# Audio encoder block: conv tokens, layer norms, attention, feed-forward

A Trainium2 kernel in raw Bass, and a series of changes to it. Each change is traced through the code, then its result is given.

The kernel runs five engine programs side by side, each looping over pairs of batch rows, with semaphores as the only order between them. DMAs bring in `x`; the gpsimd and vector engines form a three-tap convolution, the tensor engine projects it through `lin_c`, and layer-norm statistics come from the scalar and vector engines. For each batch row the tensor engine transposes the normalised tokens, forms scores in `bank_s0` or `bank_s1` and attends through `bank_at` and `bank_o`, while the scalar engine copies results out of PSUM and takes the exponentials and the vector engine adds the residual. Once, from batch row 0, the vector engine finds the query token with the least score sum in `sums_ps` and builds `keep`, which zeroes that token's attention output in every row. The feed-forward stage then runs in pairs with alternating buffers, and the results leave by DMA from `hb_all`.

## The inputs

The reference program's inputs, by name, type and shape:

~~~text
x: float32 [16, 64, 250]
L0_tok_conv_w: float32 [64, 1, 3]
L0_tok_conv_b: float32 [64]
L0_tok_lin_w: float32 [128, 64]
L0_tok_lin_b: float32 [128]
L0_tok_emb: float32 [64, 128]
L0_tok_ln_g: float32 [128]
L0_tok_ln_b: float32 [128]
L0_attn_kernel: float32 [3, 128, 128]
L0_ffn_W1: float32 [128, 128]
L0_ffn_b1: float32 [128]
L0_ffn_W2: float32 [128, 128]
L0_ffn_b2: float32 [128]
~~~

## The kernel

This version passes the check below.

~~~python
from contextlib import ExitStack
import concourse.bass as bass
from concourse import mybir
ALU = mybir.AluOpType
ACT = mybir.ActivationFunctionType
AX_X = mybir.AxisListType.X
F32 = mybir.dt.float32
BF16 = mybir.dt.bfloat16
EPS = 1e-5
SCORE_SCALE = 1.0 / 64 ** 0.5
def audio_tower(nc, x, tok_pack, weights, rows, out):
    NB, C, T = x.shape
    D = out.shape[2]
    H = T // 2
    NP = NB // 2
    DV = D + 1
    x_pairs = x.rearrange("(k h) c t -> k (h c) t", h=2)
    out_pairs = out.rearrange("(j b) (a p) d -> j p (b a) d", b=2, p=H)
    with ExitStack() as ctx:
        def sb(name, shape, dt=F32):
            return ctx.enter_context(nc.sbuf_tensor(name, shape, dt))
        def sem(name):
            return ctx.enter_context(nc.semaphore(name))
        def bank(name):
            return ctx.enter_context(nc.psum_tensor(name, [128, 512], F32))
        bank_x = [bank("bank_x0"), bank("bank_x1")]
        bank_np, bank_v, bank_s0, bank_s1, bank_at, bank_o = (
            bank("bank_" + n) for n in ("np", "v", "s0", "s1", "at", "o"))
        x_ps = [t[0:H, 0:2 * D].rearrange("p (a d) -> p a d", a=2) for t in bank_x]
        n1t_ps = bank_np[:, 0:T]
        p_ps = bank_np[:, 0:T]
        v_ps = bank_v[0:H, 0:2 * D].rearrange("p (a d) -> p a d", a=2)
        s_ps = [t[0:H, 0:2 * T].rearrange("p (a t) -> p a t", a=2) for t in (bank_s0, bank_s1)]
        at_ps = bank_at[0:H, 0:2 * T].rearrange("p (c s) -> p c s", c=2)
        o_ps = bank_o[0:H, 0:2 * (D + 2)].rearrange("p (a d) -> p a d", a=2)
        sums_ps = bank_v[0:H, 0:T]
        t2_ps = [t[:, 0:2 * T] for t in bank_x]
        f1_ps = [bank_s0[:, 0:2 * T], bank_v[:, 0:2 * T]]
        y_ps = [t[0:H, :].rearrange("p (n d) -> p n d", d=D) for t in (bank_np, bank_at)]
        y_last_ps = bank_x[0][0:H, :].rearrange("p (n d) -> p n d", d=D)
        tok_w = sb("tok_w", [128, 2 * D + 4])
        lin_t = tok_w[:, 0:D]
        emb_b = tok_w[:, D + 4:2 * D + 4]
        conv_b = tok_w[:, D + 3:D + 4]
        lin_c = sb("lin_c", [128, D])
        lin_mean = sb("lin_mean", [128, 1])
        emb_mean = sb("emb_mean", [128, 1])
        emb_c = sb("emb_c", [128, D])
        mean_w = sb("mean_w", [128, H])
        cb_all = sb("cb_all", [H, D])
        cb_rest = sb("cb_rest", [C + 1, D])
        cb_rest2 = sb("cb_rest2", [C + 1, D])
        cb_hi = sb("cb_hi", [C + 1, D], BF16)
        cb_mid = sb("cb_mid", [C + 1, D], BF16)
        cb_rows = sb("cb_rows", [C + 1, D], BF16)
        warm = sb("warm", [128, 64], BF16)
        ones_b = sb("ones_b", [C + 1, H], BF16)
        w_sb = sb("w_sb", [128, 5 * D + 1])
        wq_t, wk_t, w_v, w1_t, w2_t = (w_sb[:, n * D:(n + 1) * D] for n in range(5))
        b1_col = w_sb[:, 5 * D:5 * D + 1]
        qk_w = sb("qk_w", [128, D])
        rows_sb = sb("rows_sb", [H, 3 * D])
        gamma = rows_sb[:, 0:D]
        beta_4, b2_4 = (rows_sb[:, n * D:(n + 1) * D].unsqueeze(1).broadcast_to((H, 4, D)) for n in (1, 2))
        ident = sb("ident", [128, 128])
        neg_half = sb("neg_half", [H, 4])
        eps = sb("eps", [H, 4])
        neg_one = sb("neg_one", [H, 4])
        one = sb("one", [H, 4])
        token_row = sb("token_row", [H, T])
        token_col = sb("token_col", [H, 2])
        x_head = sb("x_head", [128, 4, T + 2])
        x_slot = sb("x_slot", [128, T + 2])
        tap0 = sb("tap0", [128, T])
        tap01 = sb("tap01", [128, T])
        xc = sb("xc", [128, T])
        x_first = [sb(f"x_first{p}", [H, 2, D]) for p in range(2)]
        squared = sb("squared", [H, 4, D])
        var_x = sb("var_x", [H, 4])
        var_x_eps = sb("var_x_eps", [H, 4])
        rstd_x = sb("rstd_x", [H, 4])
        scaled = sb("scaled", [H, 4, D])
        h_all = sb("h_all", [H, NB, 2 * D])
        h_pairs = h_all[:, :, :].rearrange("p (k b) d -> p k (b d)", b=2)
        h_tiles = h_all[:, :, :].rearrange("p (k b) (a d) -> p k (b a) d", b=2, a=2)
        hb_all = sb("hb_all", [H, NP, 4, D])
        bn1 = sb("bn1", [H, 4, 6])
        mv1 = sb("mv1", [H, 4, 2])
        var1_eps = sb("var1_eps", [H, 4])
        neg_mean1 = sb("neg_mean1", [H, 4])
        rstd1 = sb("rstd1", [H, 4])
        shift1 = sb("shift1", [H, 4])
        n1 = [sb(f"n1_{p}", [H, 2, D]) for p in range(2)]
        n1t = [sb(f"n1t{p}", [128, T]) for p in range(2)]
        pt = [sb(f"pt{p}", [128, T]) for p in range(2)]
        v_sb = [sb(f"v{p}", [H, 2, DV]) for p in range(2)]
        neg_max = [sb(f"neg_max{p}", [H, 2]) for p in range(2)]
        a_sb = [sb(f"a{p}", [H, 2, T]) for p in range(2)]
        at_sb = [sb(f"at{p}", [H, 2, T]) for p in range(2)]
        key_sum = sb("key_sum", [128, 1])
        least = sb("least", [H, 1])
        cand = sb("cand", [H, T])
        c0 = sb("c0", [H, 1])
        keep = sb("keep", [H, 2])
        rinv = sb("rinv", [H, 2])
        rinv_keep = sb("rinv_keep", [H, 2])
        bn2 = sb("bn2", [H, 4, 6])
        mv2 = sb("mv2", [H, 4, 2])
        var2_eps = sb("var2_eps", [H, 4])
        mean2 = sb("mean2", [H, NP, 4])
        rstd2 = sb("rstd2", [H, NP, 4])
        n2 = [sb(f"n2_{p}", [H, 4, D]) for p in range(2)]
        n2t = [sb(f"n2t{p}", [128, 2 * T]) for p in range(2)]
        g_sb = [sb(f"g{p}", [128, 2 * T]) for p in range(2)]
        landed_head = [sem(f"landed_x{k}") for k in range(4)]
        landed_x, landed_tok, landed_w, landed_rows, out_done = (
            sem(n) for n in ("landed_x", "landed_tok", "landed_w", "landed_rows", "out_done"))
        pads_zeroed, roots_consts, ident_zeroed, ident_ready, ones_ready, v_ones, iota_ready, tri_ready = (
            sem(n) for n in ("pads_zeroed", "roots_consts", "ident_zeroed", "ident_ready", "ones_ready",
                             "v_ones", "iota_ready", "tri_ready"))
        mean_w_ready, lin_centred, emb_centred, cb_mm, cb_ready, setup_step, qk_mm, qk_ready = (
            sem(n) for n in ("mean_w_ready", "lin_centred", "emb_centred", "cb_mm", "cb_ready", "setup_step",
                             "qk_mm", "qk_ready"))
        means_step, warm_ready, cb_all_ready, x_first_ready = (
            sem(n) for n in ("means_step", "warm_ready", "cb_all_ready", "x_first_ready"))
        tap0_ready, tap01_ready, conv_ready = (
            sem(n) for n in ("tap0_ready", "tap01_ready", "conv_ready"))
        xvar_ready, xvar_eps_ready, rstd_x_ready, x_scaled, h_ready = (
            sem(n) for n in ("xvar_ready", "xvar_eps_ready",
                             "rstd_x_ready", "x_scaled", "h_ready"))
        bn1_ready, stats1, eps1_ready, negm1_ready, rstd1_ready, shift1_ready, hb_ready = (
            sem(n) for n in ("bn1_ready", "stats1", "eps1_ready", "negm1_ready", "rstd1_ready",
                             "shift1_ready", "hb_ready"))
        stats2, eps2_ready, mean2_ready, rstd2_ready = (
            sem(n) for n in ("stats2", "eps2_ready", "mean2_ready", "rstd2_ready"))
        n2_ready, t2_mm, n2t_ready, f1_mm, gelu_ready, y_mm, y_ready = (
            sem(n) for n in ("n2_ready", "t2_mm", "n2t_ready", "f1_mm", "gelu_ready", "y_mm", "y_ready"))
        x_mm, n1_ready, n1t_mm, n1t_ready, p_mm, p_ready, v_mm, v_ready = (
            sem(n) for n in ("x_mm", "n1_ready", "n1t_mm", "n1t_ready", "p_mm", "p_ready", "v_mm", "v_ready"))
        s_mm, max_ready, exp_ready, at_mm, at_ready, o_mm, rinv_ready, keep_applied, resid_ready, bn2_ready = (
            sem(n) for n in ("s_mm", "max_ready", "exp_ready", "at_mm", "at_ready", "o_mm", "rinv_ready",
                             "keep_applied", "resid_ready", "bn2_ready"))
        sums_spread, sums_used, keep_ready = (
            sem(n) for n in ("sums_spread", "sums_used", "keep_ready"))
        def after(value, first):
            return not isinstance(value, int) or value >= first
        block = ctx.enter_context(nc.Block())
        @block.sync
        def _(sp):
            sp.dma_start(x_head[:, 0, 1:T + 1], x_pairs[0]).then_inc(landed_head[0], 16)
            sp.dma_start(x_head[:, 1, 1:T + 1], x_pairs[1]).then_inc(landed_head[1], 16)
            sp.dma_start(w_sb[:, :], weights).then_inc(landed_w, 16)
            sp.dma_start(x_head[:, 2, 1:T + 1], x_pairs[2]).then_inc(landed_head[2], 16)
            sp.dma_start(x_head[:, 3, 1:T + 1], x_pairs[3]).then_inc(landed_head[3], 16)
            sp.dma_start(x_slot[:, 1:T + 1], x_pairs[4]).then_inc(landed_x, 16)
            with sp.Fori(5, NP) as k:
                sp.wait_ge(conv_ready, k)
                sp.dma_start(x_slot[:, 1:T + 1], x_pairs[k]).then_inc(landed_x, 16)
            with sp.Fori(0, NP - 1) as j:
                sp.wait_ge(y_ready, 2 * j + 2)
                sp.dma_start(out_pairs[j], hb_all[:, j, :, :]).then_inc(out_done, 16)
            for b in (NB - 2, NB - 1):
                sp.wait_ge(y_ready, b + 1)
                tiles = slice(2 * (b % 2), 2 * (b % 2) + 2)
                sp.dma_start(out_pairs[NP - 1][:, tiles, :], hb_all[:, NP - 1, tiles, :]).then_inc(out_done, 16)
            sp.wait_ge(out_done, 16 * (NP + 1))
        @block.gpsimd
        def _(pool):
            def first_tap(src):
                pool.tensor_scalar(tap0[:, :], src[:, 0:T], tok_w[:, D:D + 1], conv_b,
                                   ALU.mult, ALU.add).then_inc(tap0_ready, 1)
            def root_x(pair, par=0, m=2):
                tiles, done = slice(2 * par, 2 * par + 2 * m), 2 * pair + par + m
                pool.wait_ge(xvar_ready, 2 * done)
                pool.tensor_tensor(var_x_eps[:, tiles], var_x[:, tiles], eps[:, tiles], ALU.add)\
                    .then_inc(xvar_eps_ready, m)
                pool.wait_ge(xvar_eps_ready, done)
                pool.tensor_tensor(rstd_x[:, tiles], var_x_eps[:, tiles], neg_half[:, tiles], ALU.pow)\
                    .then_inc(rstd_x_ready, m)
            def root_1(pair, par=0, m=2):
                tiles, done = slice(2 * par, 2 * par + 2 * m), 2 * pair + par + m
                pool.wait_ge(stats1, done)
                pool.tensor_tensor(var1_eps[:, tiles], mv1[:, tiles, 1], eps[:, tiles], ALU.add).then_inc(eps1_ready, m)
                if after(pair, 1):
                    pool.tensor_tensor(neg_mean1[:, tiles], mv1[:, tiles, 0], neg_one[:, tiles], ALU.mult)\
                        .then_inc(negm1_ready, m)
                pool.wait_ge(eps1_ready, done)
                if after(done, 3):
                    pool.wait_ge(n1_ready, done - 2)
                pool.tensor_tensor(rstd1[:, tiles], var1_eps[:, tiles], neg_half[:, tiles], ALU.pow)\
                    .then_inc(rstd1_ready, m)
                if after(pair, 1):
                    pool.wait_ge(negm1_ready, done - 2)
                    pool.wait_ge(rstd1_ready, done)
                    pool.tensor_tensor(shift1[:, tiles], neg_mean1[:, tiles], rstd1[:, tiles], ALU.mult)\
                        .then_inc(shift1_ready, m)
            def root_2(k):
                pool.wait_ge(stats2, k + 1)
                pool.tensor_tensor(var2_eps[:, :], mv2[:, :, 1], eps[:, :], ALU.add).then_inc(eps2_ready, 1)
                pool.tensor_tensor(mean2[:, k, :], mv2[:, :, 0], one[:, :], ALU.mult).then_inc(mean2_ready, 1)
                pool.wait_ge(eps2_ready, k + 1)
                pool.tensor_tensor(rstd2[:, k, :], var2_eps[:, :], neg_half[:, :], ALU.pow).then_inc(rstd2_ready, 1)
            def add_beta(k):
                pool.wait_ge(x_scaled, 2 * k + 2)
                pool.tensor_tensor(h_tiles[:, k, :, :], scaled[:, :, :], beta_4, ALU.add).then_inc(h_ready, 2)
            def add_b2(k):
                pool.wait_ge(resid_ready, 2 * k + 2)
                pool.tensor_tensor(hb_all[:, k, :, :], h_tiles[:, k, :, :], b2_4, ALU.add).then_inc(hb_ready, 1)
            pool.memset(x_head[:, :, 0:1], 0.0).then_inc(pads_zeroed, 1)
            pool.memset(x_head[:, :, T + 1:T + 2], 0.0).then_inc(pads_zeroed, 1)
            pool.memset(x_slot[:, 0:1], 0.0).then_inc(pads_zeroed, 1)
            pool.memset(x_slot[:, T + 1:T + 2], 0.0).then_inc(pads_zeroed, 1)
            pool.memset(neg_half[:, :], -0.5).then_inc(roots_consts, 1)
            pool.memset(eps[:, :], EPS).then_inc(roots_consts, 1)
            pool.memset(neg_one[:, :], -1.0).then_inc(roots_consts, 1)
            pool.memset(one[:, :], 1.0).then_inc(roots_consts, 1)
            pool.memset(ident[:, :], 0.0).then_inc(ident_zeroed, 1)
            for p in range(2):
                pool.memset(v_sb[p][:, :, D:DV], 1.0).then_inc(v_ones, 1)
            pool.wait_ge(ident_zeroed, 1)
            pool.affine_select(out=ident[:, :], in_=ident[:, :], compare_op=ALU.not_equal, fill=1.0,
                               base=0, pattern=[[-1, 128]], channel_multiplier=1).then_inc(ident_ready, 1)
            pool.wait_ge(pads_zeroed, 4)
            pool.wait_ge(landed_tok, 16)
            pool.wait_ge(landed_head[0], 16)
            first_tap(x_head[:, 0, :])
            pool.iota(token_row[:, :], pattern=[[-1, T]], base=T, channel_multiplier=0,
                      allow_small_or_imprecise_dtypes=True).then_inc(iota_ready, 1)
            pool.iota(token_col[:, :], pattern=[[-H, 2]], base=T, channel_multiplier=-1,
                      allow_small_or_imprecise_dtypes=True).then_inc(iota_ready, 1)
            pool.wait_ge(tap01_ready, 1)
            pool.wait_ge(landed_head[1], 16)
            first_tap(x_head[:, 1, :])
            pool.wait_ge(roots_consts, 4)
            root_x(0, 0, 1)
            root_x(0, 1, 1)
            root_1(0, 0, 1)
            root_x(1, 0, 1)
            root_1(0, 1, 1)
            pool.wait_ge(tap01_ready, 2)
            pool.wait_ge(landed_head[2], 16)
            first_tap(x_head[:, 2, :])
            root_x(1, 1, 1)
            root_1(1, 0, 1)
            pool.wait_ge(landed_head[3], 16)
            pool.wait_ge(tap01_ready, 3)
            first_tap(x_head[:, 3, :])
            root_1(1, 1, 1)
            root_x(2)
            pool.wait_ge(landed_rows, 16)
            add_beta(2)
            pool.wait_ge(landed_x, 16)
            pool.wait_ge(tap01_ready, 4)
            first_tap(x_slot)
            pool.wait_ge(landed_w, 16)
            for w in (w1_t, w2_t):
                pool.affine_select(out=w, in_=w, compare_op=ALU.is_ge, fill=0.0, base=0,
                                   pattern=[[1, D]], channel_multiplier=-1).then_inc(tri_ready, 1)
            with pool.Fori(1, NP - 4) as k:
                root_1(k + 1)
                root_x(k + 2)
                pool.wait_ge(landed_x, 16 * k + 16)
                pool.wait_ge(tap01_ready, k + 4)
                add_beta(k + 2)
                first_tap(x_slot)
                root_2(k - 1)
            for k in range(NP - 4, NP - 2):
                root_1(k + 1)
                root_x(k + 2)
                add_beta(k + 2)
                root_2(k - 1)
            root_1(NP - 1)
            root_2(NP - 3)
            add_b2(0)
            add_b2(1)
            root_2(NP - 2)
            add_b2(2)
            root_2(NP - 1)
            with pool.Fori(3, NP) as k:
                add_b2(k)
        @block.tensor
        def _(pe):
            def turn_n1(b, par):
                pe.wait_ge(n1_ready, b + 1)
                for a in range(2):
                    last = nc.tensor.transpose(n1t_ps[:, a * H:(a + 1) * H], n1[par][:, a, :], ident[0:H, 0:H])
                last.then_inc(n1t_mm, 1)
            def queries(b, par):
                pe.wait_ge(n1t_ready, b + 1)
                nc.tensor.matmul(p_ps, qk_w[:, :], n1t[par][:, :], start=True, stop=True).then_inc(p_mm, 1)
            def values(b, par):
                for a in range(2):
                    last = nc.tensor.matmul(v_ps[:, a, :], n1t[par][:, a * H:(a + 1) * H], w_v,
                                            start=True, stop=True)
                last.then_inc(v_mm, 1)
            def scores(b, par):
                pe.wait_ge(p_ready, b + 1)
                for a in range(2):
                    last = nc.tensor.matmul(s_ps[par][:, a, :], pt[par][:, a * H:(a + 1) * H], n1t[par][:, :],
                                            start=True, stop=True)
                last.then_inc(s_mm, 1)
            def turn_a(b, par):
                pe.wait_ge(exp_ready, b + 1)
                for a in range(2):
                    for c in range(2):
                        last = nc.tensor.transpose(at_ps[:, c, a * H:(a + 1) * H],
                                                   a_sb[par][:, a, c * H:(c + 1) * H], ident[0:H, 0:H])
                last.then_inc(at_mm, 1)
            def attend(b, par):
                pe.wait_ge(at_ready, b + 1)
                if after(b, 1):
                    pe.wait_ge(resid_ready, b)
                for a in range(2):
                    for c in range(2):
                        last = nc.tensor.matmul(o_ps[:, a, 0:DV], at_sb[par][:, c, a * H:(a + 1) * H],
                                                v_sb[par][:, c, :], start=(c == 0), stop=(c == 1))
                last.then_inc(o_mm, 1)
            def project(pair):
                pe.wait_ge(conv_ready, pair + 1)
                for a in range(2):
                    for par in range(2):
                        half = slice(par * C, (par + 1) * C)
                        nc.tensor.matmul(x_ps[par][:, a, :], xc[half, a * H:(a + 1) * H], lin_c[half, :],
                                         start=True, stop=False)
                    for par in range(2):
                        last = nc.tensor.matmul(x_ps[par][:, a, :], ones_b[:, 0:H], cb_rows[:, :],
                                                start=False, stop=True)
                        if a == 1:
                            last.then_inc(x_mm, 1)
            def keep_warm(count):
                for _ in range(count):
                    nc.tensor.matmul(bank_o[0:64, :], warm[:, :], warm[:, :].unsqueeze(1).broadcast_to((128, 8, 64)),
                                     start=True, stop=True)
            pe.wait_ge(warm_ready, 1)
            keep_warm(9)
            pe.wait_ge(ones_ready, 1)
            pe.wait_ge(mean_w_ready, 2)
            pe.wait_ge(emb_centred, 1)
            nc.tensor.matmul(bank_s0[0:H, 0:D], mean_w[:, :], emb_c[:, :], start=True, stop=True)\
                .then_inc(cb_mm, 1)
            keep_warm(1)
            pe.wait_ge(lin_centred, 1)
            pe.wait_ge(conv_ready, 1)
            for par in range(2):
                half = slice(par * C, (par + 1) * C)
                for a in range(2):
                    last = nc.tensor.matmul(x_ps[par][:, a, :], xc[half, a * H:(a + 1) * H], lin_c[half, :],
                                            start=True, stop=True)
                last.then_inc(x_mm, 1)
            pe.wait_ge(landed_w, 16)
            nc.tensor.matmul(bank_v[:, 0:D], wq_t, wk_t, start=True, stop=True).then_inc(qk_mm, 1)
            keep_warm(5)
            pe.wait_ge(cb_ready, 3)
            pe.wait_ge(x_first_ready, 2)
            project(1)
            keep_warm(9)
            pe.wait_ge(ident_ready, 1)
            turn_n1(0, 0)
            pe.wait_ge(qk_ready, 1)
            queries(0, 0)
            values(0, 0)
            scores(0, 0)
            turn_n1(1, 1)
            queries(1, 1)
            values(1, 1)
            pe.wait_ge(x_scaled, 4)
            project(2)
            turn_a(0, 0)
            scores(1, 1)
            turn_n1(2, 0)
            pe.wait_ge(v_ready, 2)
            pe.wait_ge(n1t_ready, 1)
            nc.tensor.matmul(sums_ps, key_sum[:, :].broadcast_to((128, H)), pt[0][:, :], start=True, stop=True).then_inc(sums_spread, 1)
            pe.wait_ge(v_ones, 2)
            attend(0, 0)
            pe.wait_ge(sums_used, 1)
            with pe.Fori(1, NP - 2) as k:
                queries(2 * k, 0)
                values(2 * k, 0)
                pe.wait_ge(x_scaled, 2 * k + 4)
                project(k + 2)
                turn_a(2 * k - 1, 1)
                scores(2 * k, 0)
                turn_n1(2 * k + 1, 1)
                attend(2 * k - 1, 1)
                queries(2 * k + 1, 1)
                values(2 * k + 1, 1)
                turn_a(2 * k, 0)
                scores(2 * k + 1, 1)
                turn_n1(2 * k + 2, 0)
                attend(2 * k, 0)
            for b in range(NB - 4, NB - 1):
                queries(b, b % 2)
                values(b, b % 2)
                turn_a(b - 1, 1 - b % 2)
                scores(b, b % 2)
                turn_n1(b + 1, 1 - b % 2)
                attend(b - 1, 1 - b % 2)
            def turn_n2(j, par):
                pe.wait_ge(n2_ready, j + 1)
                if after(j, 2):
                    pe.wait_ge(n2t_ready, j - 1)
                for n in range(4):
                    last = nc.tensor.transpose(t2_ps[par][:, n * H:(n + 1) * H], n2[par][:, n, :], ident[0:H, 0:H])
                last.then_inc(t2_mm, 1)
            def up(j, par):
                pe.wait_ge(n2t_ready, j + 1)
                if after(j, 2):
                    pe.wait_ge(gelu_ready, j - 1)
                nc.tensor.matmul(f1_ps[par], w1_t, n2t[par][:, :], start=True, stop=True).then_inc(f1_mm, 1)
            def down(j, par, banks=None):
                pe.wait_ge(gelu_ready, j + 1)
                if after(j, 2):
                    pe.wait_ge(y_ready, 2 * j - 2)
                for n in range(4):
                    bank = banks[n // 2] if banks else y_ps[par]
                    last = nc.tensor.matmul(bank[:, n, :], g_sb[par][:, n * H:(n + 1) * H], w2_t,
                                            start=True, stop=True)
                    if n % 2:
                        last.then_inc(y_mm, 1)
            queries(NB - 1, 1)
            values(NB - 1, 1)
            turn_n2(0, 0)
            turn_a(NB - 2, 0)
            scores(NB - 1, 1)
            turn_n2(1, 1)
            attend(NB - 2, 0)
            pe.wait_ge(tri_ready, 2)
            up(0, 0)
            turn_a(NB - 1, 1)
            up(1, 1)
            attend(NB - 1, 1)
            turn_n2(2, 0)
            down(0, 0)
            turn_n2(3, 1)
            up(2, 0)
            down(1, 1)
            with pe.Fori(1, NP // 2 - 1) as m:
                turn_n2(2 * m + 2, 0)
                up(2 * m + 1, 1)
                down(2 * m, 0)
                turn_n2(2 * m + 3, 1)
                up(2 * m + 2, 0)
                down(2 * m + 1, 1)
            up(NP - 1, 1)
            down(NP - 2, 0)
            down(NP - 1, 1, (y_ps[1], y_last_ps))
        @block.scalar
        def _(act):
            act.dma_start(tok_w[:, :], tok_pack).then_inc(landed_tok, 16)
            act.dma_start(rows_sb[:, :], rows.broadcast_to((H, 3 * D))).then_inc(landed_rows, 16)
            def squares(n, src=x_ps):
                nc.scalar.activation(squared[:, n, :], src[n // 2][:, n % 2, :], ACT.Square, scale=float(D) ** -0.5,
                                     accum_out=var_x[:, n:n + 1]).then_inc(xvar_ready, 1)
            def normalize_1(pair, par):
                act.wait_ge(shift1_ready, 2 * pair - 1 + par)
                for a in range(2):
                    n = 2 * par + a
                    last = nc.scalar.activation(n1[par][:, a, :], h_pairs[:, pair, n * D:(n + 1) * D], ACT.Identity,
                                                bias=shift1[:, n:n + 1], scale=rstd1[:, n:n + 1])
                last.then_inc(n1_ready, 1)
            def out_n1t(b, par):
                act.wait_ge(n1t_mm, b + 1)
                nc.scalar.activation(n1t[par][:, :], n1t_ps, ACT.Copy).then_inc(n1t_ready, 1)
            def out_p(b, par):
                act.wait_ge(p_mm, b + 1)
                nc.scalar.activation(pt[par][:, :], p_ps, ACT.Copy).then_inc(p_ready, 1)
            def out_v(b, par):
                act.wait_ge(v_mm, b + 1)
                nc.scalar.activation(v_sb[par][:, :, 0:D], v_ps, ACT.Copy).then_inc(v_ready, 1)
            def exps(b, par):
                act.wait_ge(max_ready, b + 1)
                for a in range(2):
                    last = nc.scalar.activation(a_sb[par][:, a, :], s_ps[par][:, a, :], ACT.Exp,
                                                bias=neg_max[par][:, a:a + 1])
                last.then_inc(exp_ready, 1)
            def out_at(b, par):
                act.wait_ge(at_mm, b + 1)
                nc.scalar.activation(at_sb[par][:, :, :], at_ps, ACT.Copy).then_inc(at_ready, 1)
            def step(k, xs=True):
                normalize_1(k, 1)
                out_p(2 * k, 0)
                out_v(2 * k, 0)
                if xs:
                    act.wait_ge(x_mm, 2 * k + 6)
                    squares(0)
                    squares(1)
                out_at(2 * k - 1, 1)
                if xs:
                    squares(2)
                    squares(3)
                out_n1t(2 * k + 1, 1)
                exps(2 * k, 0)
                out_p(2 * k + 1, 1)
                normalize_1(k + 1, 0)
                out_at(2 * k, 0)
                out_v(2 * k + 1, 1)
                out_n1t(2 * k + 2, 0)
                exps(2 * k + 1, 1)
            def head_squares(b, par):
                act.wait_ge(x_mm, b + 1)
                act.wait_ge(xvar_eps_ready, b - 1)
                squares(2 * par)
                squares(2 * par + 1)
            for n in range(4):
                act.wait_ge(x_first_ready, n // 2 + 1)
                squares(n, x_first)
            act.wait_ge(qk_mm, 1)
            nc.scalar.activation(qk_w[:, :], bank_v[:, 0:D], ACT.Copy, scale=SCORE_SCALE).then_inc(qk_ready, 1)
            head_squares(2, 0)
            head_squares(3, 1)
            act.wait_ge(n1t_mm, 1)
            nc.scalar.activation(n1t[0][:, :], n1t_ps, ACT.Identity, accum_out=key_sum[:, :]).then_inc(n1t_ready, 1)
            out_p(0, 0)
            out_v(0, 0)
            out_n1t(1, 1)
            out_p(1, 1)
            exps(0, 0)
            out_v(1, 1)
            normalize_1(1, 0)
            act.wait_ge(x_mm, 6)
            squares(0)
            squares(1)
            out_at(0, 0)
            squares(2)
            squares(3)
            out_n1t(2, 0)
            exps(1, 1)
            with act.Fori(1, NP - 2) as k:
                step(k)
            step(NP - 2, xs=False)
            def out_n2t(j, par):
                act.wait_ge(t2_mm, j + 1)
                if after(j, 2):
                    act.wait_ge(f1_mm, j - 1)
                nc.scalar.activation(n2t[par][:, :], t2_ps[par], ACT.Copy).then_inc(n2t_ready, 1)
            def gelu(j, par):
                act.wait_ge(f1_mm, j + 1)
                nc.scalar.activation(g_sb[par][:, :], f1_ps[par], ACT.Gelu, bias=b1_col).then_inc(gelu_ready, 1)
            normalize_1(NP - 1, 1)
            out_p(NB - 2, 0)
            out_v(NB - 2, 0)
            out_at(NB - 3, 1)
            out_n1t(NB - 1, 1)
            exps(NB - 2, 0)
            out_p(NB - 1, 1)
            out_v(NB - 1, 1)
            out_n2t(0, 0)
            out_at(NB - 2, 0)
            out_n2t(1, 1)
            exps(NB - 1, 1)
            out_at(NB - 1, 1)
            gelu(0, 0)
            with act.Fori(1, NP // 2) as m:
                for par in (1, 0):
                    out_n2t(2 * m + 1 - par, 1 - par)
                    gelu(2 * m - par, par)
            gelu(NP - 1, 1)
        @block.vector
        def _(dve):
            steps = [0]
            def chain(ins):
                steps[0] += 1
                ins.then_inc(setup_step, 1)
                dve.wait_ge(setup_step, steps[0])
            def second_tap(k, src):
                if isinstance(k, int) and k >= 1:
                    dve.wait_ge(conv_ready, k)
                dve.wait_ge(tap0_ready, k + 1)
                nc.vector.scalar_tensor_tensor(tap01[:, :], src[:, 1:T + 1], tok_w[:, D + 1:D + 2], tap0[:, :],
                                               ALU.mult, ALU.add).then_inc(tap01_ready, 1)
            def third_tap(k, src):
                dve.wait_ge(tap01_ready, k + 1)
                if after(k, 1):
                    dve.wait_ge(x_mm, 2 * k)
                nc.vector.scalar_tensor_tensor(xc[:, :], src[:, 2:T + 2], tok_w[:, D + 2:D + 3], tap01[:, :],
                                               ALU.mult, ALU.add).then_inc(conv_ready, 1)
            def scale_x(pair, par=0, m=2, src=x_ps):
                done = 2 * pair + par + m
                dve.wait_ge(rstd_x_ready, done)
                for n in range(2 * par, 2 * par + 2 * m):
                    last = nc.vector.scalar_tensor_tensor(scaled[:, n, :], src[n // 2][:, n % 2, :], rstd_x[:, n:n + 1],
                                                          gamma, ALU.mult, ALU.mult)
                last.then_inc(x_scaled, m)
            def stats_1(pair, par=0, m=2):
                dve.wait_ge(h_ready, 2 * pair + par + m)
                for n in range(2 * par, 2 * par + 2 * m):
                    last = nc.vector.bn_stats(bn1[:, n, :], h_pairs[:, pair, n * D:(n + 1) * D])
                last.then_inc(bn1_ready, m)
            def aggregate_1(par=0, m=2):
                for n in range(2 * par, 2 * par + 2 * m):
                    last = nc.vector.bn_aggr(mv1[:, n, :], bn1[:, n, :])
                last.then_inc(stats1, m)
            def head_h(pair, par, src):
                scale_x(pair, par, 1, src)
                dve.wait_ge(x_scaled, 2 * pair + par + 1)
                nc.vector.tensor_tensor(h_tiles[:, pair, 2 * par:2 * par + 2, :], scaled[:, 2 * par:2 * par + 2, :],
                                        beta_4[:, 0:2, :], ALU.add).then_inc(h_ready, 1)
            def head_stats(pair, par):
                b = 2 * pair + par
                stats_1(pair, par, 1)
                dve.wait_ge(bn1_ready, b + 1)
                if b >= 2:
                    dve.wait_ge(rstd1_ready, b - 1)
                    dve.wait_ge(n1_ready, b - 1)
                aggregate_1(par, 1)
            def head_n1(par):
                dve.wait_ge(rstd1_ready, par + 1)
                for n in (2 * par, 2 * par + 1):
                    last = nc.vector.tensor_scalar(n1[par][:, n % 2, :], h_tiles[:, 0, n, :], mv1[:, n, 0:1],
                                                   rstd1[:, n:n + 1], ALU.subtract, ALU.mult)
                last.then_inc(n1_ready, 1)
            def row_max(b, par):
                dve.wait_ge(s_mm, b + 1)
                nc.vector.tensor_reduce(neg_max[par][:, :], s_ps[par], AX_X, ALU.max, negate=True).then_inc(max_ready, 1)
            def residual(b):
                dve.wait_ge(o_mm, b + 1)
                nc.vector.reciprocal(rinv[:, :], o_ps[:, :, D]).then_inc(rinv_ready, 1)
                dve.wait_ge(rinv_ready, b + 1)
                nc.vector.tensor_tensor(rinv_keep[:, :], rinv[:, :], keep[:, :], ALU.mult).then_inc(keep_applied, 1)
                dve.wait_ge(keep_applied, b + 1)
                for a in range(2):
                    h = h_all[:, b, a * D:(a + 1) * D]
                    last = nc.vector.scalar_tensor_tensor(h, o_ps[:, a, 0:D], rinv_keep[:, a:a + 1], h,
                                                          ALU.mult, ALU.add)
                last.then_inc(resid_ready, 1)
            def stats_2(k, par):
                dve.wait_ge(resid_ready, 2 * k + 1 + par)
                for n in (2 * par, 2 * par + 1):
                    last = nc.vector.bn_stats(bn2[:, n, :], h_pairs[:, k, n * D:(n + 1) * D])
                last.then_inc(bn2_ready, 1)
            def aggregate_2():
                for n in range(4):
                    last = nc.vector.bn_aggr(mv2[:, n, :], bn2[:, n, :])
                last.then_inc(stats2, 1)
            nc.vector.memset(warm[:, :], 1.0).then_inc(warm_ready, 1)
            nc.vector.memset(mean_w[0:C, :], 1.0 / C).then_inc(mean_w_ready, 1)
            nc.vector.memset(mean_w[C:, :], 1.0).then_inc(mean_w_ready, 1)
            nc.vector.memset(ones_b[:, :], 1.0).then_inc(ones_ready, 1)
            chain(nc.vector.memset(cb_rows[:, :], 0.0))
            dve.wait_ge(landed_tok, 16)
            nc.vector.tensor_reduce(lin_mean[:, :], lin_t, AX_X, ALU.add).then_inc(means_step, 1)
            nc.vector.tensor_reduce(emb_mean[:, :], emb_b, AX_X, ALU.add).then_inc(means_step, 1)
            dve.wait_ge(means_step, 2)
            nc.vector.tensor_scalar(lin_mean[:, :], lin_mean[:, :], 1.0 / D, None, ALU.mult).then_inc(means_step, 1)
            nc.vector.tensor_scalar(emb_mean[:, :], emb_mean[:, :], 1.0 / D, None, ALU.mult).then_inc(means_step, 1)
            dve.wait_ge(means_step, 4)
            nc.vector.tensor_scalar(emb_c[:, :], emb_b, emb_mean[:, :], None, ALU.subtract)\
                .then_inc(emb_centred, 1)
            second_tap(0, x_head[:, 0, :])
            nc.vector.tensor_scalar(lin_c[:, :], lin_t, lin_mean[:, :], None, ALU.subtract).then_inc(lin_centred, 1)
            third_tap(0, x_head[:, 0, :])
            dve.wait_ge(cb_mm, 1)
            cb_ps = bank_s0[0:C + 1, 0:D]
            nc.vector.tensor_copy(cb_all[:, :], bank_s0[0:H, 0:D]).then_inc(cb_all_ready, 1)
            chain(nc.vector.tensor_copy(cb_hi[:, :], cb_ps))
            chain(nc.vector.tensor_tensor(cb_rest[:, :], cb_ps, cb_hi[:, :], ALU.subtract))
            dve.wait_ge(cb_all_ready, 1)
            for par in range(2):
                dve.wait_ge(x_mm, par + 1)
                nc.vector.tensor_tensor(x_first[par][:, :, :], x_ps[par], cb_all[:, :].unsqueeze(1).broadcast_to((H, 2, D)),
                                        ALU.add).then_inc(x_first_ready, 1)
            chain(nc.vector.tensor_copy(cb_mid[:, :], cb_rest[:, :]))
            chain(nc.vector.tensor_tensor(cb_rest2[:, :], cb_rest[:, :], cb_mid[:, :], ALU.subtract))
            nc.vector.tensor_copy(cb_rows[0:1, :], cb_hi[0:1, :]).then_inc(cb_ready, 1)
            nc.vector.tensor_copy(cb_rows[32:33, :], cb_mid[32:33, :]).then_inc(cb_ready, 1)
            nc.vector.tensor_copy(cb_rows[64:65, :], cb_rest2[64:65, :]).then_inc(cb_ready, 1)
            second_tap(1, x_head[:, 1, :])
            third_tap(1, x_head[:, 1, :])
            dve.wait_ge(landed_rows, 16)
            head_h(0, 0, x_first)
            head_stats(0, 0)
            head_h(0, 1, x_first)
            head_n1(0)
            head_stats(0, 1)
            head_h(1, 0, x_ps)
            head_n1(1)
            head_stats(1, 0)
            second_tap(2, x_head[:, 2, :])
            row_max(0, 0)
            third_tap(2, x_head[:, 2, :])
            head_h(1, 1, x_ps)
            head_stats(1, 1)
            second_tap(3, x_head[:, 3, :])
            row_max(1, 1)
            dve.wait_ge(sums_spread, 1)
            chain(nc.vector.tensor_reduce(least[:, :], sums_ps, AX_X, ALU.min))
            dve.wait_ge(iota_ready, 2)
            nc.vector.scalar_tensor_tensor(cand[:, :], sums_ps, least[:, :], token_row[:, :],
                                           ALU.is_le, ALU.mult).then_inc(sums_used, 1)
            third_tap(3, x_head[:, 3, :])
            scale_x(2)
            dve.wait_ge(sums_used, 1)
            chain(nc.vector.tensor_reduce(c0[:, :], cand[:, :], AX_X, ALU.max))
            nc.vector.tensor_scalar(keep[:, :], token_col[:, :], c0[:, :], None, ALU.not_equal).then_inc(keep_ready, 1)
            def from_scores(k):
                stats_2(k - 1, 0)
                residual(2 * k - 1)
                stats_2(k - 1, 1)
                scale_x(k + 2)
                dve.wait_ge(bn2_ready, 2 * k)
                row_max(2 * k + 1, 1)
                aggregate_2()
            dve.wait_ge(keep_ready, 1)
            residual(0)
            stats_1(2)
            dve.wait_ge(bn1_ready, 6)
            dve.wait_ge(shift1_ready, 2)
            aggregate_1()
            row_max(2, 0)
            second_tap(4, x_slot)
            third_tap(4, x_slot)
            from_scores(1)
            with dve.Fori(2, NP - 3) as k:
                residual(2 * k - 2)
                stats_1(k + 1)
                dve.wait_ge(bn1_ready, 2 * k + 4)
                second_tap(k + 3, x_slot)
                aggregate_1()
                third_tap(k + 3, x_slot)
                row_max(2 * k, 0)
                from_scores(k)
            def finish(j, y, first=0, m=2):
                tiles = slice(2 * first, 2 * first + 2 * m)
                dve.wait_ge(hb_ready, j + 1)
                dve.wait_ge(y_mm, 2 * j + first + m)
                nc.vector.tensor_tensor(hb_all[:, j, tiles, :], y[:, tiles, :], hb_all[:, j, tiles, :],
                                        ALU.add).then_inc(y_ready, m)
            def normalize_2(j, par):
                dve.wait_ge(mean2_ready, j + 1)
                dve.wait_ge(rstd2_ready, j + 1)
                if after(j, 2):
                    dve.wait_ge(t2_mm, j - 1)
                for n in range(4):
                    last = nc.vector.tensor_scalar(n2[par][:, n, :], h_pairs[:, j, n * D:(n + 1) * D],
                                                   mean2[:, j, n:n + 1], rstd2[:, j, n:n + 1],
                                                   ALU.subtract, ALU.mult)
                last.then_inc(n2_ready, 1)
            for k in range(NP - 3, NP):
                residual(2 * k - 2)
                if k < NP - 1:
                    stats_1(k + 1)
                    dve.wait_ge(bn1_ready, 2 * k + 4)
                    aggregate_1()
                else:
                    normalize_2(1, 1)
                row_max(2 * k, 0)
                stats_2(k - 1, 0)
                residual(2 * k - 1)
                if k < NP - 2:
                    scale_x(k + 2)
                elif k < NP - 1:
                    normalize_2(0, 0)
                row_max(2 * k + 1, 1)
                stats_2(k - 1, 1)
                dve.wait_ge(bn2_ready, 2 * k)
                dve.wait_ge(rstd2_ready, k - 1)
                aggregate_2()
            residual(NB - 2)
            stats_2(NP - 1, 0)
            normalize_2(2, 0)
            normalize_2(3, 1)
            residual(NB - 1)
            stats_2(NP - 1, 1)
            dve.wait_ge(bn2_ready, NB)
            dve.wait_ge(rstd2_ready, NP - 1)
            aggregate_2()
            for j in range(4, NP):
                normalize_2(j, j % 2)
                finish(j - 4, y_ps[j % 2])
            for j in range(NP - 4, NP - 1):
                finish(j, y_ps[j % 2])
            finish(NP - 1, y_ps[1], 0, 1)
            finish(NP - 1, y_last_ps, 1, 1)
def kernel(x, L0_tok_conv_w, L0_tok_conv_b, L0_tok_lin_w, L0_tok_lin_b, L0_tok_emb, L0_tok_ln_g, L0_tok_ln_b,
           L0_attn_kernel, L0_ffn_W1, L0_ffn_b1, L0_ffn_W2, L0_ffn_b2):
    import numpy as np
    import concourse.bacc as bacc
    from concourse.bass_utils import run_bass_kernel_spmd
    tok = np.concatenate([L0_tok_lin_w.T, L0_tok_conv_w[:, 0, :], L0_tok_conv_b[:, None]], axis=1)
    emb = np.concatenate([L0_tok_emb, L0_tok_lin_b[None, :],
                          np.zeros((2 * tok.shape[0] - L0_tok_emb.shape[0] - 1, L0_tok_emb.shape[1]), L0_tok_emb.dtype)])
    arrays = {
        "x_dram": np.ascontiguousarray(x),
        "tok_dram": np.ascontiguousarray(np.concatenate([np.concatenate([tok, tok], axis=0), emb], axis=1)),
        "weights_dram": np.ascontiguousarray(np.concatenate(
            [L0_attn_kernel[0].T, L0_attn_kernel[1].T, L0_attn_kernel[2], L0_ffn_W1.T, L0_ffn_W2.T,
             L0_ffn_b1[:, None]], axis=1)),
        "rows_dram": np.ascontiguousarray(np.concatenate([L0_tok_ln_g, L0_tok_ln_b, L0_ffn_b2])[None, :]),
    }
    nc = bacc.Bacc("TRN2", target_bir_lowering=False, num_devices=1)
    args = [nc.dram_tensor(n, a.shape, mybir.dt.from_np(a.dtype), kind="ExternalInput").ap()
            for n, a in arrays.items()]
    out_shape = (x.shape[0], x.shape[2], L0_tok_lin_w.shape[0])
    args.append(nc.dram_tensor("out_dram", out_shape, F32, kind="ExternalOutput").ap())
    audio_tower(nc, *args)
    r = run_bass_kernel_spmd(nc, [arrays], core_ids=[0])
    return r.results[0]["out_dram"]
~~~

## The check

Each version is built for the chip and then run in the instruction-level simulator with its race detector on. The run must end, and the outputs must be finite and agree with the reference within bounds. A version can fail by a data race (a PSUM bank conflict among them), a semaphore race, a deadlock, NaN or inf, wrong values, a read of memory that it has not written, or a refusal by the build. The simulator fills memory that was never written with NaN and refuses most reads of bytes that still belong to an earlier tile.

## Change 1, to the kernel above

~~~diff
--- before.py
+++ after.py
@@ -14,6 +14,7 @@
     H = T // 2
     NP = NB // 2
     DV = D + 1
+    BIG = float(4 * T)
     x_pairs = x.rearrange("(k h) c t -> k (h c) t", h=2)
     out_pairs = out.rearrange("(j b) (a p) d -> j p (b a) d", b=2, p=H)
     with ExitStack() as ctx:
@@ -62,6 +63,7 @@
         rows_sb = sb("rows_sb", [H, 3 * D])
         gamma = rows_sb[:, 0:D]
         beta_4, b2_4 = (rows_sb[:, n * D:(n + 1) * D].unsqueeze(1).broadcast_to((H, 4, D)) for n in (1, 2))
+        ones_f = sb("ones_f", [H, H])
         ident = sb("ident", [128, 128])
         neg_half = sb("neg_half", [H, 4])
         eps = sb("eps", [H, 4])
@@ -97,8 +99,10 @@
         neg_max = [sb(f"neg_max{p}", [H, 2]) for p in range(2)]
         a_sb = [sb(f"a{p}", [H, 2, T]) for p in range(2)]
         at_sb = [sb(f"at{p}", [H, 2, T]) for p in range(2)]
-        key_sum = sb("key_sum", [128, 1])
+        row_sum = sb("row_sum", [H, 2])
+        sum_diag = sb("sum_diag", [H, T])
         least = sb("least", [H, 1])
+        cand0 = sb("cand0", [H, T])
         cand = sb("cand", [H, T])
         c0 = sb("c0", [H, 1])
         keep = sb("keep", [H, 2])
@@ -140,8 +144,8 @@
         s_mm, max_ready, exp_ready, at_mm, at_ready, o_mm, rinv_ready, keep_applied, resid_ready, bn2_ready = (
             sem(n) for n in ("s_mm", "max_ready", "exp_ready", "at_mm", "at_ready", "o_mm", "rinv_ready",
                              "keep_applied", "resid_ready", "bn2_ready"))
-        sums_spread, sums_used, keep_ready = (
-            sem(n) for n in ("sums_spread", "sums_used", "keep_ready"))
+        sums_diagonal, sums_spread, sums_used, keep_ready = (
+            sem(n) for n in ("sums_diagonal", "sums_spread", "sums_used", "keep_ready"))
         def after(value, first):
             return not isinstance(value, int) or value >= first
         block = ctx.enter_context(nc.Block())
@@ -333,7 +337,7 @@
                                      start=True, stop=True)
             pe.wait_ge(warm_ready, 1)
             keep_warm(9)
-            pe.wait_ge(ones_ready, 1)
+            pe.wait_ge(ones_ready, 2)
             pe.wait_ge(mean_w_ready, 2)
             pe.wait_ge(emb_centred, 1)
             nc.tensor.matmul(bank_s0[0:H, 0:D], mean_w[:, :], emb_c[:, :], start=True, stop=True)\
@@ -369,8 +373,8 @@
             scores(1, 1)
             turn_n1(2, 0)
             pe.wait_ge(v_ready, 2)
-            pe.wait_ge(n1t_ready, 1)
-            nc.tensor.matmul(sums_ps, key_sum[:, :].broadcast_to((128, H)), pt[0][:, :], start=True, stop=True).then_inc(sums_spread, 1)
+            pe.wait_ge(sums_diagonal, 1)
+            nc.tensor.matmul(sums_ps, ones_f[:, :], sum_diag[:, :], start=True, stop=True).then_inc(sums_spread, 1)
             pe.wait_ge(v_ones, 2)
             attend(0, 0)
             pe.wait_ge(sums_used, 1)
@@ -509,8 +513,7 @@
             nc.scalar.activation(qk_w[:, :], bank_v[:, 0:D], ACT.Copy, scale=SCORE_SCALE).then_inc(qk_ready, 1)
             head_squares(2, 0)
             head_squares(3, 1)
-            act.wait_ge(n1t_mm, 1)
-            nc.scalar.activation(n1t[0][:, :], n1t_ps, ACT.Identity, accum_out=key_sum[:, :]).then_inc(n1t_ready, 1)
+            out_n1t(0, 0)
             out_p(0, 0)
             out_v(0, 0)
             out_n1t(1, 1)
@@ -637,6 +640,7 @@
             nc.vector.memset(mean_w[0:C, :], 1.0 / C).then_inc(mean_w_ready, 1)
             nc.vector.memset(mean_w[C:, :], 1.0).then_inc(mean_w_ready, 1)
             nc.vector.memset(ones_b[:, :], 1.0).then_inc(ones_ready, 1)
+            nc.vector.memset(ones_f[:, :], 1.0).then_inc(ones_ready, 1)
             chain(nc.vector.memset(cb_rows[:, :], 0.0))
             dve.wait_ge(landed_tok, 16)
             nc.vector.tensor_reduce(lin_mean[:, :], lin_t, AX_X, ALU.add).then_inc(means_step, 1)
@@ -682,16 +686,22 @@
             head_h(1, 1, x_ps)
             head_stats(1, 1)
             second_tap(3, x_head[:, 3, :])
+            dve.wait_ge(exp_ready, 1)
+            chain(nc.vector.tensor_reduce(row_sum[:, :], s_ps[0], AX_X, ALU.add))
+            for a in range(2):
+                last = nc.vector.tensor_scalar(sum_diag[:, a * H:(a + 1) * H], ident[0:H, 0:H], row_sum[:, a:a + 1],
+                                               None, ALU.mult)
+            last.then_inc(sums_diagonal, 1)
             row_max(1, 1)
             dve.wait_ge(sums_spread, 1)
             chain(nc.vector.tensor_reduce(least[:, :], sums_ps, AX_X, ALU.min))
-            dve.wait_ge(iota_ready, 2)
-            nc.vector.scalar_tensor_tensor(cand[:, :], sums_ps, least[:, :], token_row[:, :],
-                                           ALU.is_le, ALU.mult).then_inc(sums_used, 1)
+            nc.vector.tensor_scalar(cand0[:, :], sums_ps, least[:, :], BIG, ALU.is_gt, ALU.mult).then_inc(sums_used, 1)
             third_tap(3, x_head[:, 3, :])
             scale_x(2)
             dve.wait_ge(sums_used, 1)
-            chain(nc.vector.tensor_reduce(c0[:, :], cand[:, :], AX_X, ALU.max))
+            dve.wait_ge(iota_ready, 2)
+            chain(nc.vector.tensor_tensor(cand[:, :], cand0[:, :], token_row[:, :], ALU.add))
+            chain(nc.vector.tensor_reduce(c0[:, :], cand[:, :], AX_X, ALU.min))
             nc.vector.tensor_scalar(keep[:, :], token_col[:, :], c0[:, :], None, ALU.not_equal).then_inc(keep_ready, 1)
             def from_scores(k):
                 stats_2(k - 1, 0)
~~~

The change drops `key_sum`, has the vector engine sum rows of `s_ps[0]`, spreads the sums by a matmul of `ones_f` with `sum_diag`, and chooses the token by a minimum over `cand`. Two things are to be checked: whether the read of `s_ps[0]` is ordered between `scores(0, 0)` and the next write of `bank_s0`, and whether the minimum over `cand` yields the `token_col` value of the least sum.

`scores(0, 0)` gives `s_mm` its first increment, and `row_max(0, 0)` waits for it. The vector engine later waits for `exp_ready` at 1, given by the last read in `exps(0, 0)`, so its new read and the scalar engine's do not meet in `bank_s0`, the collision described by the Trainium skill in "PSUM — Partial Sum Buffer". The reduce into `row_sum` sits in `chain` and is complete before the `sum_diag` writes raise `sums_diagonal`. The tensor engine waits for that and for `sums_used`; `scores(2 * k, 0)`, the next writer of `bank_s0`, comes after both. The read lies between the two writes.

`sum_diag` holds `row_sum[p, a]` in row p, column a*H + p, and 0 elsewhere, so the product with `ones_f` puts token t's sum in column t of every partition. `cand0` is 0 at the least sum and 4T elsewhere. `token_row` holds T - t, so the least sum's entry is at most T and all others exceed 4T. The minimum is T - t, which `token_col` holds for that token.

Verdict: it passes the check.

Result: the version passed the check.

## Change 2, on top of change 1

~~~diff
--- before.py
+++ after.py
@@ -228,9 +228,9 @@
             pool.wait_ge(landed_tok, 16)
             pool.wait_ge(landed_head[0], 16)
             first_tap(x_head[:, 0, :])
-            pool.iota(token_row[:, :], pattern=[[-1, T]], base=T, channel_multiplier=0,
+            pool.iota(token_row[:, :], pattern=[[1, T]], base=0, channel_multiplier=0,
                       allow_small_or_imprecise_dtypes=True).then_inc(iota_ready, 1)
-            pool.iota(token_col[:, :], pattern=[[-H, 2]], base=T, channel_multiplier=-1,
+            pool.iota(token_col[:, :], pattern=[[H, 2]], base=0, channel_multiplier=1,
                       allow_small_or_imprecise_dtypes=True).then_inc(iota_ready, 1)
             pool.wait_ge(tap01_ready, 1)
             pool.wait_ge(landed_head[1], 16)
@@ -695,13 +695,13 @@
             row_max(1, 1)
             dve.wait_ge(sums_spread, 1)
             chain(nc.vector.tensor_reduce(least[:, :], sums_ps, AX_X, ALU.min))
-            nc.vector.tensor_scalar(cand0[:, :], sums_ps, least[:, :], BIG, ALU.is_gt, ALU.mult).then_inc(sums_used, 1)
+            dve.wait_ge(iota_ready, 2)
+            nc.vector.scalar_tensor_tensor(cand[:, :], sums_ps, least[:, :], token_row[:, :],
+                                           ALU.is_le, ALU.mult).then_inc(sums_used, 1)
             third_tap(3, x_head[:, 3, :])
             scale_x(2)
             dve.wait_ge(sums_used, 1)
-            dve.wait_ge(iota_ready, 2)
-            chain(nc.vector.tensor_tensor(cand[:, :], cand0[:, :], token_row[:, :], ALU.add))
-            chain(nc.vector.tensor_reduce(c0[:, :], cand[:, :], AX_X, ALU.min))
+            chain(nc.vector.tensor_reduce(c0[:, :], cand[:, :], AX_X, ALU.max))
             nc.vector.tensor_scalar(keep[:, :], token_col[:, :], c0[:, :], None, ALU.not_equal).then_inc(keep_ready, 1)
             def from_scores(k):
                 stats_2(k - 1, 0)
~~~

The change makes `token_row` and `token_col` count up from 0 and forms `cand` as an `ALU.is_le` mask times `token_row`, reduced by maximum. Two things are to be checked: whether the maximum over `cand` names the least sum's token at every index, 0 included, and whether `cand` is formed only after both iotas finish and before `sums_used` lets `bank_v` be rewritten.

`token_row` holds t in column t, and `token_col` holds a*H + p, which is t for partition p of half a. `cand` is t where `sums_ps` is at or below `least` and 0 elsewhere; `least` is the minimum of the same values, so its own column passes the mask. For t above 0 the maximum is t against zeros. For t equal to 0 every entry is 0, the maximum is 0, and `token_col` is 0 only at partition 0 of half 0. `c0` names the token in both cases.

Each iota adds 1 to `iota_ready`, and `dve.wait_ge(iota_ready, 2)` precedes `cand`. The gpsimd engine issues both behind waits on DMAs and its own memsets, so the count is reached. `sums_used` is attached to the instruction that reads `sums_ps` and writes `cand`. `pe.wait_ge(sums_used, 1)` stands before the loop whose `values(2 * k, 0)` next writes `bank_v`; `attend(0, 0)` in between writes `bank_o`. The last read ends before the bank changes.

Verdict: it passes the check.

Result: the version passed the check.

## Change 3, to the kernel above

~~~diff
--- before.py
+++ after.py
@@ -140,8 +140,8 @@
         s_mm, max_ready, exp_ready, at_mm, at_ready, o_mm, rinv_ready, keep_applied, resid_ready, bn2_ready = (
             sem(n) for n in ("s_mm", "max_ready", "exp_ready", "at_mm", "at_ready", "o_mm", "rinv_ready",
                              "keep_applied", "resid_ready", "bn2_ready"))
-        sums_spread, sums_used, keep_ready = (
-            sem(n) for n in ("sums_spread", "sums_used", "keep_ready"))
+        key_sum_ready, sums_spread, sums_used, keep_ready = (
+            sem(n) for n in ("key_sum_ready", "sums_spread", "sums_used", "keep_ready"))
         def after(value, first):
             return not isinstance(value, int) or value >= first
         block = ctx.enter_context(nc.Block())
@@ -682,6 +682,7 @@
             head_h(1, 1, x_ps)
             head_stats(1, 1)
             second_tap(3, x_head[:, 3, :])
+            nc.vector.tensor_reduce(key_sum[:, :], n1t[0][:, :], AX_X, ALU.add).then_inc(key_sum_ready, 1)
             row_max(1, 1)
             dve.wait_ge(sums_spread, 1)
             chain(nc.vector.tensor_reduce(least[:, :], sums_ps, AX_X, ALU.min))
~~~

The change adds a vector-engine `tensor_reduce` of `n1t[0]` into `key_sum`, which increments a new semaphore `key_sum_ready`, and keeps the scalar engine's `accum_out` into `key_sum`. Two things are to be checked: whether the matmul into `sums_ps` is ordered against every write of `key_sum`, and whether the reduce finishes reading `n1t[0]` before `out_n1t(2, 0)` overwrites it.

`key_sum` now has two writers. The scalar engine's `accum_out` comes with the first increment of `n1t_ready`, which the matmul into `sums_ps` waits for. The vector engine's `tensor_reduce` raises `key_sum_ready` instead. The tensor engine's waits ahead of the matmul reach furthest into the vector program through `x_scaled` at 4, raised by `scale_x` in `head_h(1, 1, x_ps)`. Behind that come the addition of `beta_4`, `head_stats(1, 1)` and `second_tap(3, x_head[:, 3, :])`, and only then the reduce. Its write of `key_sum` and the matmul's read are unordered.

`out_n1t(2, 0)` waits for `n1t_mm` at 3, and the waits before it, `x_mm` at 6 among them, reach back to the same `scale_x`. Its write of `n1t[0]` is therefore unordered with the reduce's read, a second fault. The first is met earlier: `out_v(1, 1)` precedes the normalisation that releases `turn_n1(2, 0)`, so the matmul follows those transposes with every wait met, while `out_n1t(2, 0)` still needs their increment. The read of `key_sum` is a data race.

Verdict: it fails with a data race.

Result: the version failed with a data race.

~~~text
RaceCondition: Single-core race (core 0)
READ(key_sum) without proper synchronization with prior op WRITE(key_sum) which is DVE instruction #62, but this READ is only synchronized with DVE instructions through #55.
Prior Instruction I-1050 : DVE TensorReduce out=[dt.float32@key_sum_set:[[1, 128], [1, 1]]] in=[dt.float32@n1t0_set:[[250, 128], [1, 250]]] op=AluOpType.add axis=AxisListType.X  update:S[key_sum_ready]++1
Current Instruction I-436 :  PE Matmult wait:S[n1t_ready]>=1 out=[dt.float32@bank_v_set:[[512, 125], [1, 250]]] in=[dt.float32@pt0_set:[[250, 128], [1, 250]], dt.float32@key_sum_set:[[1, 128], [0, 125]]] start_tensor_calc=True stop_tensor_calc=True tile_size=(128, 128) tile_position=(0, 0)  update:S[sums_spread]++1
~~~

## Change 4, to the kernel above

~~~diff
--- before.py
+++ after.py
@@ -140,8 +140,8 @@
         s_mm, max_ready, exp_ready, at_mm, at_ready, o_mm, rinv_ready, keep_applied, resid_ready, bn2_ready = (
             sem(n) for n in ("s_mm", "max_ready", "exp_ready", "at_mm", "at_ready", "o_mm", "rinv_ready",
                              "keep_applied", "resid_ready", "bn2_ready"))
-        sums_spread, sums_used, keep_ready = (
-            sem(n) for n in ("sums_spread", "sums_used", "keep_ready"))
+        key_sum_ready, sums_spread, sums_used, keep_ready = (
+            sem(n) for n in ("key_sum_ready", "sums_spread", "sums_used", "keep_ready"))
         def after(value, first):
             return not isinstance(value, int) or value >= first
         block = ctx.enter_context(nc.Block())
@@ -369,7 +369,7 @@
             scores(1, 1)
             turn_n1(2, 0)
             pe.wait_ge(v_ready, 2)
-            pe.wait_ge(n1t_ready, 1)
+            pe.wait_ge(key_sum_ready, 1)
             nc.tensor.matmul(sums_ps, key_sum[:, :].broadcast_to((128, H)), pt[0][:, :], start=True, stop=True).then_inc(sums_spread, 1)
             pe.wait_ge(v_ones, 2)
             attend(0, 0)
@@ -509,8 +509,7 @@
             nc.scalar.activation(qk_w[:, :], bank_v[:, 0:D], ACT.Copy, scale=SCORE_SCALE).then_inc(qk_ready, 1)
             head_squares(2, 0)
             head_squares(3, 1)
-            act.wait_ge(n1t_mm, 1)
-            nc.scalar.activation(n1t[0][:, :], n1t_ps, ACT.Identity, accum_out=key_sum[:, :]).then_inc(n1t_ready, 1)
+            out_n1t(0, 0)
             out_p(0, 0)
             out_v(0, 0)
             out_n1t(1, 1)
@@ -682,6 +681,7 @@
             head_h(1, 1, x_ps)
             head_stats(1, 1)
             second_tap(3, x_head[:, 3, :])
+            nc.vector.tensor_reduce(key_sum[:, :], n1t[0][:, :], AX_X, ALU.add).then_inc(key_sum_ready, 1)
             row_max(1, 1)
             dve.wait_ge(sums_spread, 1)
             chain(nc.vector.tensor_reduce(least[:, :], sums_ps, AX_X, ALU.min))
~~~

The change computes `key_sum` with a vector-engine `tensor_reduce` of `n1t[0]` instead of the scalar engine's `accum_out`, and the tensor engine waits on `key_sum_ready`. Two things are to be checked: whether the matmul into `sums_ps` reads `key_sum` only after the reduce completes, and whether `n1t[0]` keeps the values of `out_n1t(0, 0)` until the reduce has read them.

`key_sum` has one writer, the `tensor_reduce`, which adds 1 to `key_sum_ready`. `pe.wait_ge(key_sum_ready, 1)` stands directly before the matmul that reads it. The reduce's input exists too: `row_max(0, 0)` waited for `s_mm` at 1, and `scores(0, 0)` follows `out_n1t(0, 0)` through `p_ready`. The matmul reads a finished sum.

The next writer of `n1t[0]` is `out_n1t(2, 0)`. It waits for `n1t_mm` at 3, raised by `turn_n1(2, 0)`, which the tensor engine issues before its wait on `key_sum_ready`, so that wait holds nothing back here. Earlier scalar-engine waits are `shift1_ready` at 1, `x_mm` at 6 and `at_mm` at 1. The second comes from `project(2)` and the third from `turn_a(0, 0)`, which follows it; both stand behind `x_scaled` at 4, raised by `scale_x` in `head_h(1, 1, x_ps)`, and the first rests on older vector work. After that `scale_x` the vector engine has an addition, two `bn_stats`, two `bn_aggr` and a tap before the reduce. The overwrite and the reduce's read are unordered: a data race, in which batch row 2 can enter the sum.

Verdict: it fails with a data race.

Result: the version failed with a data race.

~~~text
RaceCondition: Single-core race (core 0)
WRITE(n1t0) without proper synchronization with prior op READ(n1t0) which is DVE instruction #62, but this WRITE is only synchronized with DVE instructions through #55.
Prior Instruction I-1050 : DVE TensorReduce out=[dt.float32@key_sum_set:[[1, 128], [1, 1]]] in=[dt.float32@n1t0_set:[[250, 128], [1, 250]]] op=AluOpType.add axis=AxisListType.X  update:S[key_sum_ready]++1
Current Instruction I-767 : ACT Activation wait:S[n1t_mm]>=3 out=[dt.float32@n1t0_set:[[250, 128], [1, 250]]] in=[dt.float32@bank_np_set:[[512, 128], [1, 250]], 0, 1, 0] func=ActivationFunctionType.Copy  update:S[n1t_ready]++1
~~~

## Change 5, on top of change 1

~~~diff
--- before.py
+++ after.py
@@ -228,9 +228,9 @@
             pool.wait_ge(landed_tok, 16)
             pool.wait_ge(landed_head[0], 16)
             first_tap(x_head[:, 0, :])
-            pool.iota(token_row[:, :], pattern=[[-1, T]], base=T, channel_multiplier=0,
+            pool.iota(token_row[:, :], pattern=[[1, T]], base=0, channel_multiplier=0,
                       allow_small_or_imprecise_dtypes=True).then_inc(iota_ready, 1)
-            pool.iota(token_col[:, :], pattern=[[-H, 2]], base=T, channel_multiplier=-1,
+            pool.iota(token_col[:, :], pattern=[[H, 2]], base=0, channel_multiplier=1,
                       allow_small_or_imprecise_dtypes=True).then_inc(iota_ready, 1)
             pool.wait_ge(tap01_ready, 1)
             pool.wait_ge(landed_head[1], 16)
@@ -337,7 +337,7 @@
                                      start=True, stop=True)
             pe.wait_ge(warm_ready, 1)
             keep_warm(9)
-            pe.wait_ge(ones_ready, 2)
+            pe.wait_ge(ones_ready, 1)
             pe.wait_ge(mean_w_ready, 2)
             pe.wait_ge(emb_centred, 1)
             nc.tensor.matmul(bank_s0[0:H, 0:D], mean_w[:, :], emb_c[:, :], start=True, stop=True)\
~~~

The change makes `token_row` and `token_col` count up from 0 and lowers the tensor engine's wait on `ones_ready` from 2 to 1. Two things are to be checked: whether the memset of `ones_f` is ordered before the matmul into `sums_ps` that reads it, and whether the minimum over `cand` equals the `token_col` entry of the token with the least sum.

The vector engine issues the memset of `ones_b`, then that of `ones_f`, each adding 1 to `ones_ready`; a wait for 1 covers `ones_b`, which `project` reads. Two lines on, `pe.wait_ge(emb_centred, 1)` waits for the write of `emb_c`, issued by the vector engine after both memsets and after the `setup_step` wait of the memset that follows them. The Trainium skill, in "TensorE: Matmul & The Clock Gate", calls the DVE a strict FIFO, so `ones_f` is written when `emb_centred` rises. The matmul into `sums_ps` stands later still, behind `pe.wait_ge(sums_diagonal, 1)`, which an even later vector instruction raises. Its read of `ones_f` is ordered.

`cand0` is 0 at the least sum and `BIG`, or 4T, elsewhere. `token_row` now holds t, from 0 to T - 1, and `dve.wait_ge(iota_ready, 2)` precedes the addition. The least sum's entry is t, at most T - 1, and every other entry is at least 4T. The minimum is t. `token_col` holds a*H + p, the same t for that partition and half, index 0 included.

Verdict: it passes the check.

Result: the version passed the check.
